# A change to a kernel

A Trainium2 kernel in Tile for eight cores. Each change is traced through the code before it is run; then its result is given, and at the end why.

## The inputs

From the reference program:

~~~python
kernel_name = 'mk_early_fusion_d1_tok_img768_r4_188ae3'
~~~

The reference program's inputs, by name, type and shape, before any split over the cores:

~~~text
x: bfloat16 [8, 3, 112, 112]
txt: bfloat16 [8, 128, 192]
L0_tok_W: bfloat16 [768, 192]
L0_tok_b: bfloat16 [192]
L0_tok_positions: bfloat16 [1, 192, 14, 14]
L0_tok_cls_embedding: bfloat16 [1, 1, 192]
L0_attn_e: bfloat16 [2, 512, 192]
L0_attn_p: bfloat16 [2, 512, 192]
L0_attn_ln_w: bfloat16 [192]
L0_attn_W_qk: bfloat16 [12, 192]
L0_attn_W_o: bfloat16 [192, 2304]
L0_attn_wte: bfloat16 [50257, 192]
L0_ffn_gate_w: bfloat16 [192, 16]
L0_ffn_gate_b: bfloat16 [16]
L0_ffn_bias: bfloat16 [16]
L0_ffn_Wu: bfloat16 [16, 192, 128]
L0_ffn_bu: bfloat16 [16, 128]
L0_ffn_Wg: bfloat16 [16, 192, 128]
L0_ffn_bg: bfloat16 [16, 128]
L0_ffn_Wd: bfloat16 [16, 128, 192]
L0_ffn_bd: bfloat16 [16, 192]
L0_ffn_sWu: bfloat16 [192, 128]
L0_ffn_sbu: bfloat16 [128]
L0_ffn_sWg: bfloat16 [192, 128]
L0_ffn_sbg: bfloat16 [128]
L0_ffn_sWd: bfloat16 [128, 192]
L0_ffn_sbd: bfloat16 [192]
~~~

## The kernel

This version passes the check below.

~~~python
import ml_dtypes
import numpy as np
import concourse.tile as tile
from concourse import mybir
from concourse.libnrt import PhysicalAddress, get_dma_mask_from_physical, logical_to_physical_core_id
BF = mybir.dt.bfloat16
F32 = mybir.dt.float32
ACTF = mybir.ActivationFunctionType
ALU = mybir.AluOpType
AX = mybir.AxisListType
ALL = ("core_a", "core_b", "hbm")
GROUPS = [list(range(8))]
ET = mybir.EngineType
ORDERED = {ET.PE, ET.Activation, ET.DVE, ET.Pool, ET.SP}
NI, NT, S, D, H, E, HID = 50, 128, 178, 192, 12, 16, 128
NP = H // 2
HS = S // 2
TW = 192
V = 50257
EPS = 1e-5
BIG = 1e30
ORDER = """
warm.8 dup:D idb_:D emb posc_:P stT:D nr:D embp pwT:A qkt stI:D yT_:D pwI:A qkc:D warm.2 ptT w2a:D w2b:D YHc:A
yI_:D YTc:A YLc:D w2c:D warm.1 ptI hI_:A alot.1:D lTL:A ahit.2:P th.0 YHI_:D lTO:A YHi:D tl.1 ahit.1:P
alot.2:D wh.0:A ahia.3:P tl.0 ahii.1:D wl.1:D lHI:A th.2 ahii.0:P alot.0:A tl.2 ahii.2:D ahia.4:P wh.2:D mk.1
YLi:D lTE:A ahia.5:P st.1 wl.2:D wl.0:A ahit.0:P aloi.1:D aloi.0:D warm.1 si.1 aloa.4:A aloa.3:D wacc.0:P zx.5
nm.1:D mk.0 p1:P st.0 zxc.5:A aloi.2:D mk.5 ex.1:A aloa.5:D si.0 nm.0:D st.5 si.5 lI:D isc rc.1:D ex.0:A
nm.5:D dv.1:D zm.0 wacc.1:P ex.5:A imin:D mk.2 rc.0:D p3:P tu.1 dv.0:D iex.1:A st.2 si.2 tc_.1:D mk.4 st.4
nm.2:D zmc.0:A tu.0 si.4 rc.5:D iex.0:A th.1 dv.5:D ws.0.0 ws.0.4 wh.1:D ws.0.2 ex.2:A nm.4:D zx.3 p2:P irc:D
ws.0.1 tc_.0:D ex.4:A wz idv:D ws.0.3 tu.5 mk.3 zxc.3:D st.3 p4:P tc_.5:A si.3 rc.4:D zm.2 rc.2:D dv.4:D
dv.2:D ws.1.1 ws.1.3 nm.3:D p5:P ws.1.0 ws.1.2 zmc.2:D ex.3:A tu.2 ws.1.4 mx.5 mine_:D zx.1 tc_.2:A zm.1
rc.3:D zxc.1:A dv.3:D ga:P itu zmc.1:D zx.0 itc:D zx.4 zxc.0:A tu.3 zx.2 zxc.4:A tc_.3:D mx.0 zxc.2:A mx.3
wdl.1:P tu.4 evd_:D mx.2 tc_.4:D pav mx.1 every_:P navg_:D mx.4 avm.0 im.5 im.2 im.1 h2_.0:D im.4 im.0 im.3
avm.1 s2.0:D rh.0:A bm h2_.1:D bc:A pw2.0:A s2.1:D rh.1:A rl.0:P hh.0:D warm.3 rt.1 pw2.1:A rt.0 rl.1:D cc2:P
nmr_.0:D rtc:A lt.1 lt.0 hh.1:D ltc:D wdl.0:P ht.1 ht.0 nmr_.1:D pg lb_:D htc:D lg_:D hd.1 gmx:D gex:A hd.6
ld:A g1:D g2:D hd.8 g3:D g4:D hd.5 g5:D g6:D g7:D sl.1:A g8:D sl.6:A g9:D mu.1:D sl.8:A sl.5:A g10:D mu.8:D
warm.3 hd.4 mu.6:D mu.5:D wft hd.2 sl.4:A wtc:D mu.4:D wx.6 wx.3 sl.2:A hd.3 wc.6:A mu.2:D wc.3:A wx.2 wm.6:D
dn.8 sl.3:A wx.7 wp.2:D yb hd.7 wc.7:A mu.3:D dn.2 wm.3:P sl.7:A wx.0 wx.1 hd.0 mu.7:D wc.0:A wc.1:A wm.7:D
dn.3 sl.0:A wm.1:D wx.4 dn.7 mu.0:D wc.4:A dn.1 wm.0:D wx.5 dn.6 wm.4:D wp.5:D dn.0 dn.4 dn.5
"""
def input_shard_spec():
    return {
        "x": (ALL, None, None, None),
        "txt": (ALL, None, None),
        "L0_attn_wte": (None, ALL),
    }
def _consts():
    p = np.arange(128)[:, None]
    loc = p % 64
    wide = np.zeros((128, 228))
    wide[:, NI : NI + 128] = np.eye(128)
    ti = np.arange(64)[None, :]
    s = np.arange(NT)[None, :]
    mi, mt = np.where(ti < NI, 0.0, BIG) + 0 * p, np.where(s <= p, 0.0, BIG)
    mrow = np.concatenate([mt, mi, mi, mt], 1)
    mirow = np.where(ti <= loc, 0.0, BIG)
    return np.concatenate([wide, mrow, mirow], 1).astype(ml_dtypes.bfloat16)
def kernel(tc: tile.TileContext, ins: dict, outs: list) -> None:
    nc = tc.nc
    out = outs[0]
    cdata = _consts()
    ctab = nc.inline_tensor(cdata, name="consts")
    with (
        tc.sbuf_pool(name="per", bufs=1) as per,
        tc.sbuf_pool(name="wk", bufs=2) as wk,
        tc.psum_pool(name="psc", bufs=4) as psc,
        tc.psum_pool(name="pjk", bufs=1) as pjk,
        tc.psum_pool(name="pms", bufs=1) as pms,
        tc.psum_pool(name="pwt", bufs=1) as pwt_,
        tc.psum_pool(name="pac", bufs=1) as pac,
        tc.manual_schedule(engines=ORDERED),
    ):
        def sc(shape, dt=F32):
            return psc.tile(shape, dt, tag="sc", name="sc")
        def ms(shape, dt=F32):
            return pms.tile(shape, dt, tag="ms", name="ms")
        def jk(shape, dt=F32):
            return pjk.tile(shape, dt, tag="jk", name="jk")
        def wb(shape, dt=F32):
            return pwt_.tile(shape, dt, tag="wb", name="wb")
        def acc(shape, dt=F32):
            return pac.tile(shape, dt, tag="ac", name="ac")
        def sb(shape, name, dt=BF):
            return per.tile(shape, dt, name=name)
        xt = sb([112, 800], "xt")
        tokw = sb([112, 8, D], "tokw")
        idb = sb([97, 2, 96], "idb")
        posc = sb([97, 2, NI], "posc")
        cst = sb([128, cdata.shape[1]], "cst")
        txt = sb([128, D], "txt")
        qk = sb([13, D], "qk")
        pos = sb([96, 2, 196], "pos")
        wo = sb([96, 2, H, D], "wo")
        wte = ins["L0_attn_wte"]
        WH = 4704
        wt = sb([128, WH], "wt")
        wt2 = sb([128, 72], "wt2")
        wu = sb([97, E + 1, 2, HID], "wu")
        wg = sb([97, E + 1, 2, HID], "wg")
        wd = sb([128, E + 1, D], "wd")
        bd = sb([128, D], "bd")
        gwb = sb([97, 2, E], "gwb")
        brow = sb([1, E], "brow")
        zeros = sb([128, 512], "zeros")
        nc.vector.memset(zeros[:], 0.0)
        nc.vector.memset(xt[0:32, 0:16], 0.0)
        nc.vector.memset(xt[32:64, :], 0.0)
        nc.vector.memset(tokw[32:64], 0.0)
        ev = sb([1, 8, 24], "ev", F32)
        nc.vector.memset(ev[:], 0.0)
        nc.vector.memset(posc[96:97], 0.0)
        nc.vector.memset(posc[96:97, :, 1:NI], 1.0)
        nc.vector.memset(wt2[:], 0.0)
        nc.vector.memset(bd[:], 0.0)
        tokv = ins["L0_tok_W"][:, :].rearrange("(p h j) d -> h p j d", p=48, h=2)
        for c in range(3):
            nc.sync.dma_start(
                out=xt[16 * c : 16 * c + 16, 16:].rearrange("p (g w) -> p g w", g=7),
                in_=ins["x"][0, c].rearrange("(g p) w -> p g w", g=7),
            )
        nc.gpsimd.dma_start(out=tokw[64:112], in_=tokv[1])
        nc.sync.dma_start(out=tokw[0:48], in_=tokv[0])
        nc.sync.dma_start(out=cst[:, 0:228], in_=ctab[:, 0:228])
        nc.sync.dma_start(out=txt[:], in_=ins["txt"][0])
        nc.gpsimd.dma_start(out=pos[:], in_=ins["L0_tok_positions"][0].rearrange("(j p) a b -> p j (a b)", j=2))
        nc.gpsimd.dma_start(
            out=posc[0:96, :, 0], in_=ins["L0_tok_cls_embedding"][0, 0].rearrange("(j p) -> p j", j=2),
            allow_slow_non_contiguous=True,
        )
        nc.gpsimd.dma_start(out=idb[96:97].rearrange("p j d -> p (j d)"), in_=ins["L0_tok_b"][:].unsqueeze(0))
        nc.sync.dma_start(out=cst[:, 228:], in_=ctab[:, 228:])
        nc.sync.dma_start(out=qk[0:12, 0:D], in_=ins["L0_attn_W_qk"][:, :])
        nc.sync.dma_start(out=qk[12:13, 0:D], in_=ins["L0_attn_ln_w"][:].unsqueeze(0))
        wide = cst[:, 0:228]
        ident = cst[:, NI : NI + 128]
        mrow = cst[:, 228 : 228 + 2 * TW]
        mirow = cst[:, 228 + 2 * TW : 292 + 2 * TW]
        wov = ins["L0_attn_W_o"][:, :].rearrange("(j p) (h e) -> p j h e", j=2, h=H)
        flat = wte[0:50176, :].rearrange("(p r) c -> p (r c)", p=128)
        big, little = [], []
        for g in range(3):
            big.append((wo[:, :, 4 * g : 4 * g + 4, :], wov[:, :, 4 * g : 4 * g + 4, :]))
        WQ = WH // 2
        for k in range(2):
            big.append((wt[:, k * WQ : k * WQ + WQ], flat[:, k * WQ : k * WQ + WQ]))
        little.append((wt2[0:27, :], wte[50176:50257, :].rearrange("(p r) c -> p (r c)", p=27)))
        little.append((gwb[0:96], ins["L0_ffn_gate_w"][:, :].rearrange("(p j) e -> p j e", j=2)))
        little.append((gwb[96:97, 0, :], ins["L0_ffn_gate_b"][:].unsqueeze(0)))
        little.append((brow[:], ins["L0_ffn_bias"][:].unsqueeze(0)))
        for dst, w, b in ((wu, "Wu", "bu"), (wg, "Wg", "bg")):
            little.append((dst[0:96, E], ins["L0_ffn_s" + w][:, :].rearrange("(p j) h -> p j h", j=2)))
            little.append((dst[96:97, E, 0, :], ins["L0_ffn_s" + b][:].unsqueeze(0)))
            little.append((dst[96:97, 0:E, 0, :], ins["L0_ffn_" + b][:, :].unsqueeze(0)))
        little.append((bd[0:E, :], ins["L0_ffn_bd"][:, :]))
        little.append((bd[E : E + 1, :], ins["L0_ffn_sbd"][:].unsqueeze(0)))
        little.append((wd[:, E, :], ins["L0_ffn_sWd"][:, :]))
        for e0 in (0, 8):
            for dst, w in ((wu, "Wu"), (wg, "Wg")):
                big.append((
                    dst[0:96, e0 : e0 + 8].rearrange("p e j h -> p e (j h)"),
                    ins["L0_ffn_" + w][e0 : e0 + 8].rearrange("e (p j) h -> p e (j h)", j=2),
                ))
        for o_, i_ in big[0:5] + little + big[5:]:
            nc.sync.dma_start(out=o_, in_=i_)
        ones = sb([128, 128], "ones")
        nc.vector.memset(ones[:], 1.0)
        ones_r = sb([1, 128], "ones_r", F32)
        nc.vector.memset(ones_r[:], 1.0)
        epsc = sb([128, 2], "epsc", F32)
        nc.vector.memset(epsc[:, 0:1], EPS * EPS)
        nc.vector.memset(epsc[:, 1:2], EPS)
        YL = sb([128, 128 + TW], "YL")
        nc.vector.memset(YL[:, 0:192], 0.0)
        YH = sb([128, TW], "YH")
        nc.vector.memset(YH[:, 0:64], 0.0)
        YTE = sb([128, NT], "YTE")
        YTO = sb([128, NT], "YTO")
        YHI = sb([128, 128], "YHI")
        yI = sb([128, D], "yI")
        hI = sb([128, D], "hI", F32)
        for z in (YTE, YTO, yI, YHI, hI):
            nc.vector.memset(z[:], 0.0)
        PI = sb([128, NP, 128], "PI")
        nc.gpsimd.memset(PI[:], 0.0)
        nreg = sb([128, 2], "nreg", F32)
        for j in range(2):
            nc.gpsimd.iota(
                nreg[:, j : j + 1], pattern=[[0, 1]], base=1 + (1 - j) * NI, channel_multiplier=1,
                allow_small_or_imprecise_dtypes=True,
            )
        hnT = sb([97, 2, S], "hnT")
        nc.vector.memset(hnT[96:97, 0, :], 1.0)
        wT = sb([128, S], "wT")
        nc.vector.memset(wT[:], 0.0)
        nc.vector.memset(wT[0 : E + 1, :], 1.0)
        every = sb([HS, 8, 2 * D], "every")
        def stats(src, n, mv):
            st = wk.tile([128, 6], F32, tag="st", name="st", bufs=4)
            nc.vector.bn_stats(out=st[0:n], in_=src)
            nc.vector.bn_aggr(out=mv, in_=st[0:n])
        ops = {}
        def op(fn):
            ops[fn.__name__] = fn
            return fn
        def copy_on(e, out, in_):
            {"A": nc.scalar.copy, "D": nc.vector.tensor_copy, "P": nc.gpsimd.tensor_copy}[e](out=out, in_=in_)
        def scale_on(e, out, in_, by):
            if e == "A":
                nc.scalar.activation(out=out, in_=in_, func=ACTF.Copy, scale=by)
            elif e == "D":
                nc.vector.tensor_scalar_mul(out=out, in0=in_, scalar1=by)
            else:
                nc.gpsimd.tensor_tensor(out=out, in0=in_, in1=by.to_broadcast(list(in_.shape)), op=ALU.mult)
        T = {}
        nc.scalar.preload_act_table_set("natural_log_exp_and_others")
        yT = sb([128, D], "yT")
        mvT = sb([128, 2], "mvT", F32)
        mvI = sb([NI, 2], "mvI", F32)
        rsT = sb([128, 1], "rsT", F32)
        rsI = sb([NI, 1], "rsI", F32)
        def rstd(out, var, a, k):
            n = out.shape[0]
            nc.scalar.activation(out=out, in_=var, func=ACTF.Ln, scale=a, bias=epsc[0:n, k : k + 1])
            nc.scalar.activation(out=out, in_=out, func=ACTF.Exp, scale=-0.5)
        @op
        def warm(e, n):
            w = jk([128, 512])
            for _ in range(n):
                nc.tensor.matmul(w[:], lhsT=zeros[:, 0:128], rhs=zeros[:], start=True, stop=True)
        @op
        def dup(e):
            nc.vector.tensor_copy(out=xt[64:112, 0:792], in_=xt[0:48, 8:800])
        @op
        def posc_(e):
            for j in range(2):
                nc.gpsimd.tensor_copy(
                    out=posc[0:96, j, 1:NI].rearrange("p (a b) -> p a b", a=7),
                    in_=pos[:, j, :].rearrange("p (a i b k) -> p a i b k", a=7, i=2, k=2)[:, :, 0, :, 0],
                )
        @op
        def stT(e):
            stats(txt[:], 128, mvT[:])
        @op
        def pwT(e):
            rstd(rsT[:], mvT[:, 1:2], 1.0 + EPS, 0)
        @op
        def idb_(e):
            nc.vector.tensor_copy(out=idb[0:96], in_=ident[0:96, 0:96].unsqueeze(1).to_broadcast([96, 2, 96]))
        @op
        def emb(e):
            T["emb"] = sc([NI, D])
            for px in range(8):
                nc.tensor.matmul(
                    T["emb"][:], lhsT=xt[:, px : px + 16 * 49 + 1 : 16], rhs=tokw[:, px, :], start=(px == 0), stop=False
                )
        @op
        def embp(e):
            for j in range(2):
                nc.tensor.matmul(
                    T["emb"][:, 96 * j : 96 * j + 96], lhsT=posc[:, j, :], rhs=idb[:, j, :], start=False, stop=(j == 1)
                )
        @op
        def qkt(e):
            pq = T["pq"] = sc([128, 2, 16], BF)
            nc.tensor.transpose(pq[:, 0, 0:13], qk[:, 0:128], ident[0:13, 0:13])
            for k in range(2):
                nc.tensor.transpose(pq[64 * k : 64 * k + 64, 1, 0:13], qk[:, 128:192], ident[0:13, 0:13])
        @op
        def stI(e):
            stats(T["emb"][:], NI, mvI[:])
        @op
        def pwI(e):
            rstd(rsI[:], mvI[:, 1:2], 1.0 + EPS, 0)
        @op
        def hI_(e):
            copy_on(e, hI[0:NI], T["emb"][:])
        @op
        def yT_(e):
            nc.vector.tensor_scalar(
                out=yT[:], in0=txt[:], scalar1=mvT[:, 0:1], scalar2=rsT[:], op0=ALU.subtract, op1=ALU.mult
            )
        @op
        def yI_(e):
            nc.vector.tensor_scalar(
                out=yI[0:NI], in0=T["emb"][:], scalar1=mvI[:, 0:1], scalar2=rsI[:], op0=ALU.subtract, op1=ALU.mult
            )
        @op
        def ptT(e):
            lo, hi = T["ptl"], T["pth"] = sc([128, 128], BF), sc([128, 128], BF)
            nc.tensor.transpose(lo[:], yT[:, 0:128], ident)
            for k in range(2):
                nc.tensor.transpose(hi[64 * k : 64 * k + 64, :], yT[:, 128:192], ident)
        @op
        def ptI(e):
            pt = T["ptI"] = ms([128, 2, NI], BF)
            nc.tensor.transpose(pt[:, 0, :], yI[0:NI, 0:128], ident[0:NI, 0:NI])
            for k in range(2):
                nc.tensor.transpose(pt[64 * k : 64 * k + 64, 1, :], yI[0:NI, 128:192], ident[0:NI, 0:NI])
        qkT = sb([128, 2, 13], "qkT", F32)
        w2 = sb([128, 2, 12], "w2", F32)
        w2h = sb([128, NP], "w2h", F32)
        @op
        def qkc(e):
            nc.vector.tensor_copy(out=qkT[:], in_=T["pq"][:, :, 0:13])
        @op
        def w2a(e):
            for j in range(2):
                nc.vector.tensor_scalar(
                    out=w2[:, j, :], in0=qkT[:, j, 0:12], scalar1=qkT[:, j, 12:13], scalar2=float(D) ** -0.25,
                    op0=ALU.mult, op1=ALU.mult,
                )
        @op
        def w2b(e):
            nc.vector.scalar_tensor_tensor(out=w2[:], in0=w2[:], scalar=-1.0, in1=w2[:], op0=ALU.mult, op1=ALU.mult)
        @op
        def w2c(e):
            w2v = w2[:, 1, :].rearrange("p (i k) -> p i k", k=2)
            nc.vector.tensor_copy(out=w2h[0:64], in_=w2v[0:64, :, 0])
            nc.vector.tensor_copy(out=w2h[64:128], in_=w2v[64:128, :, 1])
        lnlo, lnhi = qkT[:, 0, 12:13], qkT[:, 1, 12:13]
        YLT = YL[:, 192:320]
        YLE, YLO = YL[:, 0:128], YL[:, 64:192]
        @op
        def YLc(e):
            nc.vector.tensor_copy(out=YLT, in_=T["ptl"][:])
        @op
        def YHc(e):
            nc.scalar.copy(out=YH[:, 64:192], in_=T["pth"][:])
        @op
        def YTc(e):
            nc.scalar.copy(out=YTE[0:64, :], in_=T["pth"][0:64, :])
            nc.scalar.copy(out=YTO[64:128, :], in_=T["pth"][64:128, :])
        @op
        def YLi(e):
            nc.vector.tensor_copy(
                out=YL[:, 0:256].rearrange("p (c t) -> p c t", c=2)[:, :, 0:NI],
                in_=T["ptI"][:, 0, :].unsqueeze(1).to_broadcast([128, 2, NI]),
            )
        @op
        def YHi(e):
            nc.vector.tensor_copy(out=YH[:, 0:NI], in_=T["ptI"][:, 1, :])
        @op
        def YHI_(e):
            nc.vector.tensor_copy(out=YHI[0:64, 0:NI], in_=T["ptI"][0:64, 1, :])
            nc.vector.tensor_copy(out=YHI[64:128, 64 : 64 + NI], in_=T["ptI"][64:128, 1, :])
        wotl = sb([128, H, D], "wotl")
        woth = sb([128, NP, D], "woth")
        zTL = sb([128, NT], "zTL")
        zTE = sb([128, NT], "zTE")
        zTO = sb([128, NT], "zTO")
        zI = sb([128, 192], "zI")
        zHI = sb([128, 128], "zHI")
        @op
        def lTL(e):
            scale_on(e, zTL[:], YLT, lnlo)
        @op
        def lTE(e):
            scale_on(e, zTE[:], YTE[:], lnhi)
        @op
        def lTO(e):
            scale_on(e, zTO[:], YTO[:], lnhi)
        @op
        def lI(e):
            scale_on(e, zI[:], YL[:, 0:192], lnlo)
        @op
        def lHI(e):
            scale_on(e, zHI[:], YHI[:], lnhi)
        @op
        def tl(e, g):
            pw = T["tl", g] = sc([128, 4, 2, 96], BF)
            for k in range(4):
                for j in range(2):
                    nc.tensor.transpose(pw[:, k, j, :], wo[:, j, 4 * g + k, 0:128], ident[0:96, 0:96])
        @op
        def wl(e, g):
            copy_on(e, wotl[:, 4 * g : 4 * g + 4, :], T["tl", g][:].rearrange("p k j f -> p k (j f)"))
        @op
        def th(e, g):
            pw = T["th", g] = sc([128, 2, 2, 96], BF)
            for i in range(2):
                for j in range(2):
                    for k in range(2):
                        nc.tensor.transpose(
                            pw[64 * k : 64 * k + 64, i, j, :], wo[:, j, 4 * g + 2 * i + k, 128:192], ident[0:96, 0:96]
                        )
        @op
        def wh(e, g):
            copy_on(e, woth[:, 2 * g : 2 * g + 2, :], T["th", g][:].rearrange("p k j f -> p k (j f)"))
        alo = sb([128, H, TW], "alo")
        ahi = sb([128, NP, TW], "ahi")
        zt = sb([128, H, D], "zt")
        zi = sb([128, NP, D], "zi")
        wv = wotl[:].rearrange("p (i k) d -> p i k d", k=2)
        av = alo[:].rearrange("p (i k) s -> p i k s", k=2)
        def alo_part(e, i, a, b):
            for h in (2 * i, 2 * i + 1):
                scale_on(e, alo[:, h, a:b], YL[:, 128 + a : 128 + b], w2[:, 0, h : h + 1])
        @op
        def alot(e, i):
            alo_part(e, i, 64, TW)
        @op
        def aloi(e, i):
            alo_part(e, i, 0, 64)
        @op
        def aloa(e, i):
            alo_part(e, i, 0, TW)
        @op
        def ahit(e, i):
            scale_on(e, ahi[:, i, 64:TW], YH[:, 64:TW], w2h[:, i : i + 1])
        @op
        def ahii(e, i):
            scale_on(e, ahi[:, i, 0:64], YH[:, 0:64], w2h[:, i : i + 1])
        @op
        def ahia(e, i):
            scale_on(e, ahi[:, i, :], YH[:], w2h[:, i : i + 1])
        @op
        def mk(e, i):
            T["pr", i] = sc([128, 3, 128])
            nc.tensor.matmul(T["pr", i][:].rearrange("p a b -> p (a b)"), lhsT=ident, rhs=mrow, start=True, stop=False)
        @op
        def st(e, i):
            a, t, u = T["pr", i], alo[:, 2 * i : 2 * i + 2, :], ahi[:, i, :]
            nc.tensor.matmul(a[:, 0:3:2, :], lhsT=YLT, rhs=t[:, :, 64:TW], start=False, stop=False)
            nc.tensor.matmul(a[:, 0, :], lhsT=YTE[:], rhs=u[:, 64:TW], start=False, stop=False)
            nc.tensor.matmul(a[:, 2, :], lhsT=YTO[:], rhs=u[:, 64:TW], start=False, stop=False)
        @op
        def si(e, i):
            a, t, u = T["pr", i], alo[:, 2 * i : 2 * i + 2, :], ahi[:, i, :]
            nc.tensor.matmul(a[:, 1, :], lhsT=YLT, rhs=t[:, :, 0:64], start=False, stop=False)
            nc.tensor.matmul(a[:, 1, 0:64], lhsT=YTE[:], rhs=u[:, 0:64], start=False, stop=False)
            nc.tensor.matmul(a[:, 1, 64:128], lhsT=YTO[:], rhs=u[:, 0:64], start=False, stop=True)
        @op
        def zx(e, i):
            pz = T["zx", i] = sc([128, 2, D])
            nc.tensor.matmul(pz[:], lhsT=zTL[:], rhs=wotl[:, 2 * i : 2 * i + 2, :], start=True, stop=False)
            nc.tensor.matmul(pz[:, 0, :], lhsT=zTE[:], rhs=woth[:, i, :], start=False, stop=False)
            nc.tensor.matmul(pz[:, 1, :], lhsT=zTO[:], rhs=woth[:, i, :], start=False, stop=True)
        @op
        def zxc(e, i):
            copy_on(e, zt[:, 2 * i : 2 * i + 2, :], T["zx", i][:])
        @op
        def zm(e, g):
            pz = T["zm", g] = sc([128, 2, D])
            sl = slice(2 * g, 2 * g + 2)
            nc.tensor.matmul(pz[:], lhsT=zI[:, 0:128], rhs=wv[:, sl, 0, :], start=True, stop=False)
            nc.tensor.matmul(pz[:], lhsT=zI[:, 64:192], rhs=wv[:, sl, 1, :], start=False, stop=False)
            nc.tensor.matmul(pz[:], lhsT=zHI[:], rhs=woth[:, sl, :], start=False, stop=True)
        @op
        def zmc(e, g):
            copy_on(e, zi[:, 2 * g : 2 * g + 2, :], T["zm", g][:])
        def pview(i):
            return T["pr", i][:].rearrange("p a b -> p (a b)").rearrange("p (k t) -> p k t", k=2)
        @op
        def nm(e, i):
            T["nm", i] = wk.tile([128, 2], F32, tag="nm", name="nm", bufs=6)
            nc.vector.tensor_reduce(out=T["nm", i][:], in_=pview(i), axis=AX.X, op=ALU.min)
        @op
        def ex(e, i):
            T["P", i] = wk.tile([128, 2, TW], BF, tag="P", name="P", bufs=6)
            T["l", i] = wk.tile([128, 2], F32, tag="l", name="l", bufs=6)
            for k in range(2):
                nc.scalar.activation(
                    out=T["P", i][:, k, :], in_=pview(i)[:, k, :], func=ACTF.Exp, scale=-1.0,
                    bias=T["nm", i][:, k : k + 1], accum_out=T["l", i][:, k : k + 1],
                )
        @op
        def rc(e, i):
            nc.vector.reciprocal(out=T["l", i][:], in_=T["l", i][:])
        @op
        def dv(e, i):
            for k in range(2):
                scale_on(e, T["P", i][:, k, :], T["P", i][:, k, :], T["l", i][:, k : k + 1])
        @op
        def tu(e, i):
            T["tp", i] = ms([128, 3, 128], BF)
            pf = T["P", i][:].rearrange("p k t -> p (k t)")
            for c in range(3):
                nc.tensor.transpose(T["tp", i][:, c, :], pf[:, 128 * c : 128 * c + 128], ident)
        @op
        def tc_(e, i):
            T["PA", i] = wk.tile([128, 3, 128], BF, tag="PA", name="PA", bufs=6)
            copy_on(e, T["PA", i][:], T["tp", i][:])
        T["fn"] = [0, 0]
        def f_add(j, pairs):
            last = T["fn"][j] == NP
            if T["fn"][j] == 0:
                T["f", j] = (acc, sc)[j]([128, D])
            for n, (l_, r_) in enumerate(pairs):
                nc.tensor.matmul(
                    T["f", j][:], lhsT=l_, rhs=r_, start=(T["fn"][j] == 0 and n == 0),
                    stop=(last and n == len(pairs) - 1),
                )
            T["fn"][j] += 1
        @op
        def mx(e, i):
            PA = T["PA", i]
            f_add(0, [(PA[:, 2 * k, :], zt[:, 2 * i + k, :]) for k in range(2)] + [(PA[:, 1, :], zi[:, i, :])])
        Pi = sb([128, NP, 64], "Pi")
        nmi = sb([128, NP], "nmi", F32)
        li = sb([128, NP], "li", F32)
        @op
        def isc(e):
            pi = T["pi"] = sc([128, NP, 64])
            nc.tensor.matmul(pi[:], lhsT=ident, rhs=mirow.unsqueeze(1).to_broadcast([128, NP, 64]), start=True, stop=False)
            nc.tensor.matmul(pi[:], lhsT=YLE, rhs=av[:, :, 0, 0:64], start=False, stop=False)
            nc.tensor.matmul(pi[:], lhsT=YLO, rhs=av[:, :, 1, 0:64], start=False, stop=False)
            nc.tensor.matmul(pi[:], lhsT=YHI[:], rhs=ahi[:, :, 0:64], start=False, stop=True)
        @op
        def imin(e):
            nc.vector.tensor_reduce(out=nmi[:], in_=T["pi"][:], axis=AX.X, op=ALU.min)
        @op
        def iex(e, h):
            for i in (0, 1, 2) if h == 0 else (3, 4, 5):
                nc.scalar.activation(
                    out=Pi[:, i, :], in_=T["pi"][:, i, :], func=ACTF.Exp, scale=-1.0, bias=nmi[:, i : i + 1],
                    accum_out=li[:, i : i + 1],
                )
        @op
        def irc(e):
            nc.vector.reciprocal(out=li[:], in_=li[:])
        @op
        def idv(e):
            nc.vector.tensor_tensor(
                out=Pi[:], in0=Pi[:], in1=li[:].unsqueeze(2).to_broadcast([128, NP, 64]), op=ALU.mult
            )
        @op
        def itu(e):
            pt = T["it"] = ms([128, NP, NI], BF)
            for i in range(NP):
                for k in range(2):
                    a = slice(64 * k, 64 * k + NI)
                    nc.tensor.transpose(pt[64 * k : 64 * k + 64, i, :], Pi[a, i, :], ident[a, a])
        @op
        def itc(e):
            copy_on(e, PI[:, :, 0:NI], T["it"][:])
        @op
        def im(e, i):
            f_add(1, [(PI[:, i, :], zi[:, i, :])])
        T["wn"] = 0
        @op
        def wacc(e, k):
            nc.gpsimd.dma_start(
                out=wt[:, k * WQ : k * WQ + WQ], in_=flat[:, WH + k * WQ : WH + k * WQ + WQ], accum_op=ALU.add,
                max_dma_last_dim=2352,
            )
        def wmat(rhs, n):
            if T["wn"] == 0:
                T["pwte"] = wb([128, 480])
            nc.tensor.matmul(T["pwte"][:, 0:n], lhsT=ones[:], rhs=rhs, start=(T["wn"] == 0), stop=(T["wn"] == 10))
            T["wn"] += 1
        @op
        def ws(e, k, q):
            a = k * WQ + 480 * q
            b = min(a + 480, k * WQ + WQ)
            wmat(wt[:, a:b], b - a)
        @op
        def wz(e):
            wmat(wt2[:], 72)
        wsum = sb([128, 2, D], "wsum")
        ws6 = sb([128, 6, D], "ws6", F32)
        wh3 = sb([128, 3, D], "wh3", F32)
        mine = sb([1, 24], "mine", F32)
        def padd(o_, a_, b_):
            nc.gpsimd.tensor_tensor(out=o_, in0=a_, in1=b_, op=ALU.add)
        @op
        def p1(e):
            padd(ws6[:], wotl[:, 0:6, :], wotl[:, 6:12, :])
        @op
        def p2(e):
            padd(wh3[:], woth[:, 0:3, :], woth[:, 3:6, :])
        @op
        def p3(e):
            padd(ws6[:, 0:3], ws6[:, 0:3], ws6[:, 3:6])
        @op
        def p4(e):
            padd(wh3[:, 0], wh3[:, 0], wh3[:, 1])
            padd(ws6[:, 0], ws6[:, 0], ws6[:, 1])
        @op
        def p5(e):
            padd(wsum[:, 1], wh3[:, 0], wh3[:, 2])
            padd(wsum[:, 0], ws6[:, 0], ws6[:, 2])
        @op
        def wdl(e, k):
            nc.gpsimd.dma_start(
                out=wd[:, 8 * k : 8 * k + 8, :], in_=ins["L0_ffn_Wd"][8 * k : 8 * k + 8].rearrange("e p d -> p e d")
            )
        @op
        def mine_(e):
            nc.vector.tensor_reduce(
                out=mine[:], in_=T["pwte"][0:1, :].rearrange("p (g c) -> p c g", c=24), axis=AX.X, op=ALU.add
            )
        @op
        def every_(e):
            nc.gpsimd.memset(every[:], 0.0)
        @op
        def ga(e):
            cc = T["cc"]
            cc.remote_dma_broadcast_einops(ev[:], mine[:], remote_sem=cc.sems[0], repeat="R p f -> S p R f")
            cc.wait_inc(cc.sems[0], 16, acquire=[ev[:]])
            T["cc1"].__exit__(None, None, None)
        @op
        def cc2(e):
            T["cc2"] = tc.collective(replica_groups=GROUPS, shared_outs=[every[:]], sems=1)
            T["cc"] = T["cc2"].__enter__()
        evd = sb([1, 256], "evd")
        navg = sb([128, 2], "navg")
        rows = sb([128, 3, E], "rows", F32)
        bias, gcs, gbr = rows[:, 0, :], rows[:, 1, :], rows[:, 2, :]
        @op
        def nr(e):
            nc.vector.reciprocal(out=nreg[:], in_=nreg[:])
        @op
        def evd_(e):
            evf = ev[:].rearrange("p r f -> p (r f)")
            nc.vector.tensor_copy(out=evd[:, 0:192], in_=evf)
            nc.vector.tensor_copy(out=evd[:, 192:256], in_=evf[:, 128:192])
        @op
        def pav(e):
            T["pav"] = sc([128, 2])
            for j in range(2):
                nc.tensor.matmul(
                    T["pav"][:, j : j + 1], lhsT=evd[:, 128 * j : 128 * j + 128], rhs=ones[0:1, 0:1], start=True, stop=True
                )
        @op
        def navg_(e):
            nc.vector.tensor_scalar_mul(out=navg[:], in0=T["pav"][:], scalar1=-1.0 / V)
        @op
        def avm(e, j):
            f_add(j, [(navg[:, k : k + 1].to_broadcast([128, 128]), wsum[:, k, :]) for k in range(2)])
        @op
        def bm(e):
            pb = T["pb"] = sc([128, 3, E])
            nc.tensor.matmul(pb[:, 0, :], lhsT=ones[0:1, :], rhs=brow[:], start=True, stop=True)
            for dj in range(2):
                nc.tensor.matmul(pb[:, 1, :], lhsT=ones[0:96, :], rhs=gwb[0:96, dj, :], start=(dj == 0), stop=(dj == 1))
            nc.tensor.matmul(
                pb[:, 2, :], lhsT=ident[0:97, 96:97].to_broadcast([97, 128]), rhs=gwb[:, 0, :], start=True, stop=True
            )
        @op
        def bc(e):
            nc.scalar.copy(out=rows[:], in_=T["pb"][:])
        h2 = sb([128, 2, D], "h2", F32)
        hnh = sb([128, 2, D], "hnh")
        h2h = sb([128, 2, D], "h2h")
        h2l = sb([128, 2, D], "h2l")
        hTh = sb([96, 2, S], "hTh")
        hTl = sb([96, 2, S], "hTl")
        mv2 = sb([128, 2, 2], "mv2", F32)
        rs2 = sb([128, 2], "rs2", F32)
        nmr = sb([128, 2], "nmr", F32)
        hr = sb([HS, 2, D], "hr", F32)
        @op
        def h2_(e, j):
            nc.vector.scalar_tensor_tensor(
                out=h2[:, j, :], in0=T["f", j][:], scalar=nreg[:, j : j + 1], in1=(txt, hI)[j][:],
                op0=ALU.mult, op1=ALU.add,
            )
            n, a = ((128, NI), (NI, 0))[j]
            for t in range(2):
                nc.sync.dma_start(out=hr[a // 2 : (a + n) // 2, t, :], in_=h2[t:n:2, j, :])
        @op
        def s2(e, j):
            stats(h2[:, j, :], 128, mv2[:, j, :])
        @op
        def pw2(e, j):
            rstd(rs2[:, j : j + 1], mv2[:, j, 1:2], 1.0, 1)
        @op
        def hh(e, j):
            nc.vector.tensor_scalar(
                out=hnh[:, j, :], in0=h2[:, j, :], scalar1=mv2[:, j, 0:1], scalar2=rs2[:, j : j + 1],
                op0=ALU.subtract, op1=ALU.mult,
            )
        @op
        def nmr_(e, j):
            nc.vector.scalar_tensor_tensor(
                out=nmr[:, j : j + 1], in0=mv2[:, j, 0:1], scalar=-1.0, in1=rs2[:, j : j + 1], op0=ALU.mult, op1=ALU.mult
            )
        @op
        def rh(e, j):
            copy_on(e, h2h[:, j], h2[:, j])
        @op
        def rl(e, j):
            eng = {"D": nc.vector, "P": nc.gpsimd}[e]
            eng.tensor_tensor(out=h2l[:, j], in0=h2[:, j], in1=h2h[:, j], op=ALU.subtract)
        def turn_hn(key, src, j, pool):
            if j == 1:
                T[key] = pool([96, 2, S], BF)
            a, n = (0, NI) if j else (NI, 128)
            for dj in range(2):
                nc.tensor.transpose(T[key][:, dj, a : a + n], src[0:n, j, dj:D:2], ident[0:n, 0:n])
        @op
        def ht(e, j):
            turn_hn("ht", hnh, j, sc)
        @op
        def htc(e):
            copy_on(e, hnT[0:96], T["ht"][:])
        @op
        def lt(e, j):
            turn_hn("lt", h2l, j, wb)
        @op
        def ltc(e):
            copy_on(e, hTl[:], T["lt"][:])
        @op
        def rt(e, j):
            turn_hn("rt", h2h, j, sc)
        @op
        def rtc(e):
            copy_on(e, hTh[:], T["rt"][:])
        @op
        def pg(e):
            pg = T["pg"] = wb([128, 2, E])
            for j, a in ((0, NI), (1, 0)):
                sl = slice(a, a + 128)
                for n, src in enumerate((hTh, hTl)):
                    for dj in range(2):
                        nc.tensor.matmul(
                            pg[:, j, :], lhsT=src[:, dj, sl], rhs=gwb[0:96, dj, :], start=(n + dj == 0),
                            stop=(n + dj == 2),
                        )
        lg = sb([128, 2, E], "lg", F32)
        lb = sb([128, 2, E], "lb", F32)
        @op
        def lb_(e):
            for j in range(2):
                nc.vector.scalar_tensor_tensor(
                    out=lb[:, j], in0=gcs, scalar=nmr[:, j : j + 1], in1=gbr, op0=ALU.mult, op1=ALU.add
                )
        @op
        def lg_(e):
            for j in range(2):
                nc.vector.scalar_tensor_tensor(
                    out=lg[:, j], in0=T["pg"][:, j, :], scalar=rs2[:, j : j + 1], in1=lb[:, j], op0=ALU.mult, op1=ALU.add
                )
        gm = sb([128, 2], "gm", F32)
        ge = sb([128, 2, E], "ge", F32)
        gs = sb([128, 2], "gs", F32)
        scr = sb([128, 2, E], "scr", F32)
        sbi = sb([128, 2, E], "sbi", F32)
        grp = sb([128, 2, 8], "grp", F32)
        top = sb([128, 2, 8], "top", F32)
        pen = sb([128, 2, 8], "pen", F32)
        smk = sb([128, 2, E], "smk", F32)
        top2 = sb([128, 2, 8], "top2", F32)
        msk = sb([128, 2, E], "msk", F32)
        wf = sb([128, 2, E], "wf")
        @op
        def gmx(e):
            nc.vector.tensor_reduce(out=gm[:], in_=lg[:], axis=AX.X, op=ALU.max, negate=True)
        @op
        def gex(e):
            for j in range(2):
                nc.scalar.activation(
                    out=ge[:, j], in_=lg[:, j], func=ACTF.Exp, bias=gm[:, j : j + 1], accum_out=gs[:, j : j + 1]
                )
        @op
        def g1(e):
            nc.vector.reciprocal(out=gs[:], in_=gs[:])
        @op
        def g2(e):
            nc.vector.tensor_tensor(
                out=scr[:], in0=ge[:], in1=gs[:].unsqueeze(2).to_broadcast([128, 2, E]), op=ALU.mult
            )
        @op
        def g3(e):
            nc.vector.tensor_tensor(
                out=sbi[:], in0=scr[:], in1=bias.unsqueeze(1).to_broadcast([128, 2, E]), op=ALU.add
            )
        @op
        def g4(e):
            sv = sbi[:].rearrange("p t (g k) -> p t g k", k=2)
            nc.vector.tensor_tensor(out=grp[:], in0=sv[:, :, :, 0], in1=sv[:, :, :, 1], op=ALU.add)
        @op
        def g5(e):
            for t in range(2):
                nc.vector.max(out=top[:, t, :], in_=grp[:, t, :])
        @op
        def g6(e):
            nc.vector.tensor_tensor(out=pen[:], in0=grp[:], in1=top[:, :, 3:4].to_broadcast([128, 2, 8]), op=ALU.is_lt)
        @op
        def g7(e):
            nc.vector.scalar_tensor_tensor(
                out=smk[:].rearrange("p t (g k) -> p (t g) k", k=2),
                in0=pen[:].rearrange("p t g -> p (t g)").unsqueeze(2).to_broadcast([128, 16, 2]),
                scalar=-BIG,
                in1=sbi[:].rearrange("p t (g k) -> p (t g) k", k=2),
                op0=ALU.mult,
                op1=ALU.add,
            )
        @op
        def g8(e):
            for t in range(2):
                nc.vector.max(out=top2[:, t, :], in_=smk[:, t, :])
        @op
        def g9(e):
            nc.vector.tensor_tensor(out=msk[:], in0=smk[:], in1=top2[:, :, 3:4].to_broadcast([128, 2, E]), op=ALU.is_ge)
        @op
        def g10(e):
            nc.vector.scalar_tensor_tensor(out=wf[:], in0=msk[:], scalar=2.5, in1=scr[:], op0=ALU.mult, op1=ALU.mult)
        @op
        def wft(e):
            T["wft"] = wb([E, S], BF)
            nc.tensor.transpose(T["wft"][:, 0:128], wf[:, 1, :], ident)
            nc.tensor.transpose(T["wft"][:, NI:S], wf[:, 0, :], ident)
        @op
        def wtc(e):
            copy_on(e, wT[0:E, :], T["wft"][:])
        @op
        def yb(e):
            a, z = y_next()
            for t in range(2):
                nc.tensor.matmul(T["y"][t][:], lhsT=wT[:, t:S:2], rhs=bd[:], start=a, stop=z)
        su = {}
        EARLY = (1, 4)
        T["yn"] = 0
        def y_next():
            if T["yn"] == 0:
                T["y"] = (acc([HS, D]), ms([HS, D]))
            T["yn"] += 1
            return T["yn"] == 1, T["yn"] == 10
        def wid(i):
            return 1 if i == 8 else 2
        @op
        def hd(e, i):
            w = wid(i)
            if w == 1:
                both = jk([128, 2, S])
                T["u", i], T["g", i] = both[:, 0:1], both[:, 1:2]
            else:
                pools = (acc, ms) if i in EARLY else (sc, sc)
                T["u", i], T["g", i] = [p([128, w, S])[:] for p in pools]
            for dst, wgt in ((T["u", i], wu), (T["g", i], wg)):
                for k in range(w):
                    for dj in range(2):
                        kk = 97 - dj
                        nc.tensor.matmul(
                            dst[:, k, :], lhsT=wgt[0:kk, 2 * i + k, dj, :], rhs=hnT[0:kk, dj, :],
                            start=(dj == 0), stop=(dj == 1),
                        )
        def silu_tile(i):
            su[i] = wk.tile([128, 2, S], BF, tag="su", name="su", bufs=9)
            return su[i][:, 0 : wid(i)]
        @op
        def ld(e):
            nc.scalar.preload_act_table_set("silu_and_others")
        @op
        def sl(e, i):
            nc.scalar.activation(out=silu_tile(i), in_=T["u", i], func=ACTF.Silu)
        @op
        def mu(e, i):
            s_ = su[i][:, 0 : wid(i)]
            nc.vector.tensor_tensor(out=s_, in0=T["g", i], in1=s_, op=ALU.mult)
        @op
        def gc(e, i):
            T["gc", i] = wk.tile([128, 2, S], BF, tag="gc", name="gc", bufs=3)
            nc.scalar.copy(out=T["gc", i][:], in_=T["g", i])
        @op
        def mg(e, i):
            eng = {"D": nc.vector, "P": nc.gpsimd}[e]
            eng.tensor_tensor(out=su[i][:], in0=su[i][:], in1=T["gc", i][:], op=ALU.mult)
        @op
        def wx(e, i):
            T["W", i] = (wb, jk)[i % 2]([128, 2, S])
            for k in range(2):
                x = 2 * i + k
                nc.tensor.matmul(
                    T["W", i][:, k, :], lhsT=ident[:, x : x + 1].to_broadcast([128, 128]), rhs=wT[:], start=True, stop=True
                )
        @op
        def wc(e, i):
            T["wc", i] = wk.tile([128, 2, S], BF, tag="ws", name="ws", bufs=3)
            nc.scalar.copy(out=T["wc", i][:], in_=T["W", i][:])
        @op
        def wm(e, i):
            eng = {"D": nc.vector, "P": nc.gpsimd}[e]
            eng.tensor_tensor(out=su[i][:], in0=su[i][:], in1=T["wc", i][:], op=ALU.mult)
        @op
        def wp(e, i):
            nc.vector.tensor_tensor(out=su[i][:], in0=T["W", i][:], in1=su[i][:], op=ALU.mult)
        @op
        def dn(e, i):
            a, z = y_next()
            for t in range(2):
                for k in range(wid(i)):
                    nc.tensor.matmul(
                        T["y"][t][:], lhsT=su[i][:, k, t:S:2], rhs=wd[:, 2 * i + k, :], start=(a and k == 0),
                        stop=(z and k == wid(i) - 1),
                    )
        T["cc1"] = tc.collective(replica_groups=GROUPS, shared_outs=[ev[:]], sems=1)
        T["cc"] = T["cc1"].__enter__()
        for step in ORDER.split():
            name, _, eng = step.partition(":")
            name, *arg = name.split(".")
            with nc.named_scope(step.partition(":")[0]):
                ops[name](eng, *[int(a) for a in arg])
        cc, y = T["cc"], T["y"]
        o = sb([HS, 2, D], "o")
        for t in range(2):
            nc.vector.tensor_tensor(out=o[:, t], in0=y[t][:], in1=hr[:, t], op=ALU.add)
        of = o[:].rearrange("p j d -> p (j d)")
        recv = cc.sems[0]
        for arm in tc.SwitchCoreId([mybir.EngineType.Pool]):
            phys = int(arm) % 128
            r = arm.logical % 8
            base = arm.logical - r
            cores = [logical_to_physical_core_id(base + q, arm.node_id_4, trn_type="TRN2") for q in range(8)]
            assert cores[r] == phys
            pa = PhysicalAddress.from_phys(cores[0], node_id=arm.node_id_4)
            cc.remote_dma(
                every[:, r, :], of, remote_sem=recv, pid=pa.pnc, routing_id=pa.rid,
                dma_engine_mask=get_dma_mask_from_physical(phys, cores[0]),
            )
            if r == 0:
                total = sum(get_dma_mask_from_physical(q, cores[0]).bit_count() for q in cores)
                cc.wait_inc(recv, total, acquire=[every[:]])
        T["cc2"].__exit__(None, None, None)
        nc.sync.dma_start(out=out[:, :, :].rearrange("b (p j) d -> p b (j d)", j=2), in_=every[:])
~~~

## The check

Each version is built for the chip and then run in the instruction-level simulator with its race detector on. The run must end, and the outputs must be finite and agree with the reference within bounds. A version can fail by a data race, a semaphore race, a deadlock, NaN or inf, wrong values, a read of memory that it has not written, or a refusal by the build. The simulator fills memory that was never written with NaN and refuses most reads of bytes that still belong to an earlier tile. Tile gives a tile its slot at its first write; tiles of one tag take their slots in the order in which the code first writes them, while other ready work may be reordered; a deadlock over slots is found when the kernel is built.

## Change 1, to the kernel above

~~~diff
--- before.py
+++ after.py
@@ -21,22 +21,23 @@
 BIG = 1e30
 ORDER = """
 warm.8 dup:D idb_:D emb posc_:P stT:D nr:D embp pwT:A qkt stI:D yT_:D pwI:A qkc:D warm.2 ptT w2a:D w2b:D YHc:A
-yI_:D YTc:A YLc:D w2c:D warm.1 ptI hI_:A alot.1:D lTL:A ahit.2:P th.0 YHI_:D lTO:A YHi:D tl.1 ahit.1:P
-alot.2:D wh.0:A ahia.3:P tl.0 ahii.1:D wl.1:D lHI:A th.2 ahii.0:P alot.0:A tl.2 ahii.2:D ahia.4:P wh.2:D mk.1
-YLi:D lTE:A ahia.5:P st.1 wl.2:D wl.0:A ahit.0:P aloi.1:D aloi.0:D warm.1 si.1 aloa.4:A aloa.3:D wacc.0:P zx.5
-nm.1:D mk.0 p1:P st.0 zxc.5:A aloi.2:D mk.5 ex.1:A aloa.5:D si.0 nm.0:D st.5 si.5 lI:D isc rc.1:D ex.0:A
-nm.5:D dv.1:D zm.0 wacc.1:P ex.5:A imin:D mk.2 rc.0:D p3:P tu.1 dv.0:D iex.1:A st.2 si.2 tc_.1:D mk.4 st.4
-nm.2:D zmc.0:A tu.0 si.4 rc.5:D iex.0:A th.1 dv.5:D ws.0.0 ws.0.4 wh.1:D ws.0.2 ex.2:A nm.4:D zx.3 p2:P irc:D
-ws.0.1 tc_.0:D ex.4:A wz idv:D ws.0.3 tu.5 mk.3 zxc.3:D st.3 p4:P tc_.5:A si.3 rc.4:D zm.2 rc.2:D dv.4:D
-dv.2:D ws.1.1 ws.1.3 nm.3:D p5:P ws.1.0 ws.1.2 zmc.2:D ex.3:A tu.2 ws.1.4 mx.5 mine_:D zx.1 tc_.2:A zm.1
-rc.3:D zxc.1:A dv.3:D ga:P itu zmc.1:D zx.0 itc:D zx.4 zxc.0:A tu.3 zx.2 zxc.4:A tc_.3:D mx.0 zxc.2:A mx.3
-wdl.1:P tu.4 evd_:D mx.2 tc_.4:D pav mx.1 every_:P navg_:D mx.4 avm.0 im.5 im.2 im.1 h2_.0:D im.4 im.0 im.3
-avm.1 s2.0:D rh.0:A bm h2_.1:D bc:A pw2.0:A s2.1:D rh.1:A rl.0:P hh.0:D warm.3 rt.1 pw2.1:A rt.0 rl.1:D cc2:P
-nmr_.0:D rtc:A lt.1 lt.0 hh.1:D ltc:D wdl.0:P ht.1 ht.0 nmr_.1:D pg lb_:D htc:D lg_:D hd.1 gmx:D gex:A hd.6
-ld:A g1:D g2:D hd.8 g3:D g4:D hd.5 g5:D g6:D g7:D sl.1:A g8:D sl.6:A g9:D mu.1:D sl.8:A sl.5:A g10:D mu.8:D
-warm.3 hd.4 mu.6:D mu.5:D wft hd.2 sl.4:A wtc:D mu.4:D wx.6 wx.3 sl.2:A hd.3 wc.6:A mu.2:D wc.3:A wx.2 wm.6:D
-dn.8 sl.3:A wx.7 wp.2:D yb hd.7 wc.7:A mu.3:D dn.2 wm.3:P sl.7:A wx.0 wx.1 hd.0 mu.7:D wc.0:A wc.1:A wm.7:D
-dn.3 sl.0:A wm.1:D wx.4 dn.7 mu.0:D wc.4:A dn.1 wm.0:D wx.5 dn.6 wm.4:D wp.5:D dn.0 dn.4 dn.5
+YLc:D w2c:D YTc:A alot.2:D alot.1:A ahit.2:P yI_:D ahit.1:P lTE:D warm.3 ptI lTO:D hI_:A ahit.0:P YHI_:D lTL:A
+tl.1 YHi:D alot.0:A lHI:D YLi:D ahii.2:P tl.2 ahii.1:D aloi.0:D ahia.5:P wl.1:A tl.0 aloi.1:D ahia.3:P wl.2:D
+th.2 wl.0:A ahii.0:P lI:D th.0 wh.2:D ahia.4:P mk.0 aloi.2:D st.0 aloa.5:A aloa.4:D wacc.0:P si.0 zx.5 nm.0:D
+aloa.3:A mk.2 p1:P st.2 wh.0:D si.2 zxc.5:D ex.0:A isc nm.2:D zm.0 rc.0:D imin:D ex.2:A mk.1 dv.0:D st.1
+wacc.1:P iex.1:A zmc.0:D si.1 mk.5 st.5 p3:P nm.1:D tu.0 iex.0:A si.5 th.1 rc.2:D mk.4 nm.5:D st.4 ex.1:A si.4
+dv.2:D ws.0.0 nm.4:D ws.0.2 ws.0.1 tc_.0:A wh.1:D ws.0.4 ex.5:A wz rc.1:D mk.3 irc:D dv.1:D p2:P st.3 tu.2
+idv:D si.3 ex.4:A ws.0.3 zm.1 rc.5:D nm.3:D p4:P tc_.2:A dv.5:D zx.3 zmc.1:A rc.4:D ws.1.4 dv.4:D ws.1.1
+ex.3:A ws.1.3 zxc.3:D tu.5 p5:P ws.1.0 tc_.5:D ws.1.2 rc.3:D zm.2 mine_:D itu dv.3:D zmc.2:A zx.0 ga:P itc:D
+mx.5 zxc.0:D tu.3 zx.2 tc_.3:D mx.0 zxc.2:A mx.3 tu.1 im.2 im.5 im.1 tc_.1:D im.3 im.4 im.0 every_:P zx.1
+evd_:D tu.4 pav zxc.1:A zx.4 navg_:D tc_.4:A avm.1 avm.0 zxc.4:A mx.1 h2_.1:D mx.2 s2.1:D rh.1:A mx.4 bm
+h2_.0:D rl.1:P rt.1 pw2.1:A s2.0:D bc:A wdl.1:P rh.0:A warm.1 lt.1 nmr_.1:D rt.0 rl.0:D pw2.0:A cc2:P rtc:D
+lt.0 hh.1:D ld:A nmr_.0:D ltc:D ht.1 lb_:P pg wdl.0:P lg_:D hh.0:A gmx:D gz:D warm.2 ht.0 gex:A htc:D ga1:D
+warm.1 hd.2 ga2:D ga3:D ga4:D hd.6 sl.2:A g1:D g2:D g3:D hd.8 mu.2:D sl.6:A hd.1 g4:D sl.8:A g5:D mu.6:D hd.7
+sl.1:A g6:D mu.8:D g7:D hd.3 g8:D sl.7:A mu.1:D g9:D mu.7:D hd.4 sl.3:A g10:D mu.3:D wft hd.5 sl.4:A wtc:D
+mu.4:D wx.7 wx.0 sl.5:A hd.0 wc.7:A mu.5:D wc.0:A wx.5 wm.7:D dn.8 sl.0:A wx.4 wp.5:D yb dn.7 wc.4:A mu.0:D
+wx.1 wm.4:D wx.2 dn.5 wc.1:A wm.0:D wp.2:D dn.4 wm.1:D wx.3 wx.6 dn.2 wc.3:A wc.6:A dn.1 wm.3:D dn.0 wm.6:D
+dn.3 dn.6
 """
 def input_shard_spec():
     return {
@@ -666,10 +667,15 @@
             rstd(rs2[:, j : j + 1], mv2[:, j, 1:2], 1.0, 1)
         @op
         def hh(e, j):
-            nc.vector.tensor_scalar(
-                out=hnh[:, j, :], in0=h2[:, j, :], scalar1=mv2[:, j, 0:1], scalar2=rs2[:, j : j + 1],
-                op0=ALU.subtract, op1=ALU.mult,
-            )
+            if e == "A":
+                nc.scalar.activation(
+                    out=hnh[:, j, :], in_=h2[:, j, :], func=ACTF.Identity, scale=rs2[:, j : j + 1], bias=nmr[:, j : j + 1]
+                )
+            else:
+                nc.vector.tensor_scalar(
+                    out=hnh[:, j, :], in0=h2[:, j, :], scalar1=mv2[:, j, 0:1], scalar2=rs2[:, j : j + 1],
+                    op0=ALU.subtract, op1=ALU.mult,
+                )
         @op
         def nmr_(e, j):
             nc.vector.scalar_tensor_tensor(
@@ -721,8 +727,9 @@
         lb = sb([128, 2, E], "lb", F32)
         @op
         def lb_(e):
+            eng = {"D": nc.vector, "P": nc.gpsimd}[e]
             for j in range(2):
-                nc.vector.scalar_tensor_tensor(
+                eng.scalar_tensor_tensor(
                     out=lb[:, j], in0=gcs, scalar=nmr[:, j : j + 1], in1=gbr, op0=ALU.mult, op1=ALU.add
                 )
         @op
@@ -746,12 +753,29 @@
         @op
         def gmx(e):
             nc.vector.tensor_reduce(out=gm[:], in_=lg[:], axis=AX.X, op=ALU.max, negate=True)
+        gz_ = sb([128, 2, E], "gz", F32)
+        gt = sb([128, 2, E], "gt", F32)
+        gr = sb([128, 2, E], "gr", F32)
+        @op
+        def gz(e):
+            nc.vector.tensor_tensor(
+                out=gz_[:], in0=lg[:], in1=gm[:].unsqueeze(2).to_broadcast([128, 2, E]), op=ALU.add
+            )
         @op
         def gex(e):
-            for j in range(2):
-                nc.scalar.activation(
-                    out=ge[:, j], in_=lg[:, j], func=ACTF.Exp, bias=gm[:, j : j + 1], accum_out=gs[:, j : j + 1]
-                )
+            nc.scalar.activation(out=gt[:], in_=gz_[:], func=ACTF.Tanh, scale=0.5)
+        @op
+        def ga1(e):
+            nc.vector.tensor_scalar(out=gr[:], in0=gt[:], scalar1=-1.0, scalar2=1.0, op0=ALU.mult, op1=ALU.add)
+        @op
+        def ga2(e):
+            nc.vector.reciprocal(out=gr[:], in_=gr[:])
+        @op
+        def ga3(e):
+            nc.vector.scalar_tensor_tensor(out=ge[:], in0=gt[:], scalar=1.0, in1=gr[:], op0=ALU.add, op1=ALU.mult)
+        @op
+        def ga4(e):
+            nc.vector.tensor_reduce(out=gs[:], in_=ge[:], axis=AX.X, op=ALU.add)
         @op
         def g1(e):
             nc.vector.reciprocal(out=gs[:], in_=gs[:])
~~~

### Trace

1. The diff in order.
 - `ORDER`: every step from the second line on is re-sequenced or moved between engines. It touches tags `sc` (4 banks), `ms`, `jk`, `wb`, `ac` (1 each), and rings `ws` and `su`.
 - `hh`: new ACT branch reading `h2`, `rs2`, `nmr`.
 - `lb_`: may run on Pool, reading `rows` and `nmr`.
 - `gz_`, `gt`, `gr`: three new `[128,2,16]` fp32 tiles.
 - `gex` becomes one Tanh; `gz`, `ga1` to `ga4` are new DVE steps; `gs` is now made by a reduction.

2. Are the operand producers still ahead early on? `YLc`, `w2c`, `YTc` precede `alot.2`, `ahit.2` and `lTE`. `YHi` and `YLi` precede `ahii.2` and `aloi.0`. `YLi` writes YL columns 0-49 and 128-177, while `alot` reads 192-319, so its placement cannot disturb them. For `isc`, the columns 0:64 of all heads come from `aloi.0/1/2` and `aloa.5/4/3`, and of `ahi` from `ahii.2/1/0` and `ahia.5/3/4`; all are listed earlier. `zm.0` needs `lI`, `lHI`, `wh.0`, `wl.0`, `wl.1`: all earlier. `zx.5` needs `wl.2` and `wh.2`; `zm.1` and `zx.3` need `wh.1`; present.

3. Does `sc` ever ask for a fifth bank whose reader comes later?
 - Opening: `emb`, `pq`, `ptl`, `pth` fill four. `tl.1` follows `yI_` and `hI_`; `tl.2` follows `qkc`; `tl.0` follows `YLc`; `th.2` follows `YHc` and `YTc`. `th.0` follows `wl.1`, `mk.0` follows `wl.2`, `zx.5` follows `wl.0`, `mk.2` follows `wh.2`.
 - Middle: `isc` follows `wh.0` and `zxc.5`. `zm.0` follows `ex.0`; `mk.1` has a bank too, since live tiles are pr2, pi, zm0. `mk.5` follows `ex.2`. `th.1` follows `zmc.0` and `iex.0`; `mk.4` takes the other of those two. `mk.3` follows `ex.1` and `wh.1`. `zm.1` and `zx.3` follow `ex.5` and `ex.4`.
 - Late: `im.2` opens `T["f",1]` with zm2, zx0 and zx2 already copied. `zx.1`, `pav`, `zx.4` and `bm` fit beside it. `hd.2` and `hd.6` take four, after `rtc` and `htc`; `hd.7` follows `mu.2`, `hd.3` follows `mu.6`, `hd.5` follows `mu.7`, `hd.0` follows `mu.3`.
 Every release stands earlier, so no backward wait arises.

4. The single-bank tags.
 - `ms`: ptI, tu.0 (after `YLi`), tu.2 after `tc_.0`, tu.5 after `tc_.2`, itu after `tc_.5`, tu.3 after `itc`, tu.1 after `tc_.3`, tu.4 after `tc_.1`, then hd.1, hd.4 after `mu.1`, and y after `mu.4`.
 - `ac`: f0 is read by `h2_.0`, then hd.1, hd.4 after `sl.1`, then y at `dn.8` after `sl.4`.
 - `wb`: pwte read by `mine_`; lt read by `ltc`; pg by `lg_`; wft by `wtc`; W0 by `wc.0`; W4 by `wc.4`; W2 by `wp.2`; then W6.
 - `jk`: warm tiles, hd.8 (read by `sl.8`, `mu.8`), W7, W5 (`wp.5`), W1 (`wc.1`), W3.
 Each next owner is listed after its predecessor's last reader. That closes the slot deadlock question.

5. Do accumulation counters still put start and stop right? For f0: mx.5, mx.0, mx.3, avm.0, mx.1, mx.2, mx.4 gives `fn` 0 through 6, with `last` at 6 = NP. For f1: im.2, 5, 1, 3, 4, 0, then avm.1 at 6. For pwte: 0.0, 0.2, 0.1, 0.4, wz, 0.3, 1.4, 1.1, 1.3, 1.0, 1.2 are eleven; the first covers all 480 columns and stop falls at 10. For y: dn.8, yb, dn.7, 5, 4, 2, 1, 0, 3, 6 are ten, matching `T["yn"] == 10`. The Trainium skill's PSUM page says the first matmul clears the bank's bits; each group here has its own bank.

6. Are the sums' operands made before use? mx.5 needs `zxc.5`, `zmc.2`, `tc_.5`; mx.4 needs `zxc.4`, `tc_.4`; both `avm` steps follow `navg_` and `p5`. `p2` follows `wh.1` and `p4` follows `p2` and `p3`. `dv` precedes each `tu`, and `rc` precedes each `dv`. Nothing is read unwritten.

7. The second half swaps token blocks. `turn_hn` allocates only at j == 1: `rt.1`, `lt.1`, `ht.1` all precede their j = 0 partners. Does `rh.1` precede `rl.1` and `rt.1`? Yes, and `rh.0` precedes `rl.0` and `rt.0`. The two `h2_` DMAs write `hr` rows 0-24 and 25-88, disjoint.

8. `hh.0:A` reads `nmr[:, 0]`, which the DVE branch never needed. `nmr_.0:D` stands earlier in the order. With nmr = -mean·rstd, `scale*x + bias` equals (x - mean)·rstd. Scale and bias are `[128,1]` pointers, which ACTIVATE accepts.

9. `lb_:P` uses `rows`, `nmr`, `lb`, all in SBUF. The GPSIMD ban on PSUM is therefore untouched; `bc`, `nmr_.1` and `nmr_.0` come first, and `lg_` follows. It sits after `cc2:P`, but compute and `wdl.0` on Pool involve neither `every` nor the collective's semaphore. Whether Pool takes this opcode the Trainium skill does not say.

10. Softmax chain. `gmx` stores the negated maximum, so `gz` gives z ≤ 0, and t = tanh(z/2) lies in [-1, 0]. `ga1` gives 1 - t in [1, 2], so could `ga2` divide by zero? No. `ga3` gives (1+t)/(1-t) = exp(z), and the maximal expert gives exactly 1, so `gs` ≥ 1. Each step's input is written by the step before; `ga4` writes all of `gs` before `g1`. Cancellation in 1 + t costs around 1e-7 absolute, far below typical score gaps; an expert choice could flip only on a near tie.

11. Tables: `ld` now precedes Tanh and Identity, and follows `pw2.0`, the last Ln/Exp. The Trainium skill's ScalarE page says the back end normally puts a load before any activation outside the active set, so a missing Tanh would cost time.

12. Expert tail rings. `su` has nine tiles: 2, 6, 8, 1, 7, 3, 4, 5, 0. `ws` has three: wc.1 follows `wm.7`; wc.3 and wc.6 follow `wm.4`, `wm.0` and `wm.1` as far as needed, since wc.3 needs one free slot and wc.6 a second, and three are released by then. Each `wm`/`wp` follows its `mu`, and each `dn` its scaling, except `dn.8`, which has none and follows `mu.8`.

13. Collectives: `mine_` precedes `ga`; `evd_` follows `ga`; `every_` follows the first exit and precedes `cc2`. Semaphore counts are unchanged. New tiles add 384 bytes per partition.

14. No step led to a failure. The riskiest new access is `hh.0` reading `nmr[:, 0]`, closed by `nmr_.0:D` standing before `hh.0:A`; what remains is Pool's opcode support and a near-tie in gating. The forecast is a pass.

Verdict before the run: it passes the check (chance of passing: 83 in 100).

### Result

The version was refused by the build.

~~~text
ValueError: I-967: Engine Pool is invalid for TensorScalarPtr instruction. Must be DVE. A scalar_tensor_tensor runs only on the Vector engine (DVE), and the compiler refuses the program. Use nc.vector.scalar_tensor_tensor
~~~

## Trying a fix

Step 9 of the trace left open whether Pool takes this opcode, and message I-967 answers it. `lb_:P` picks `nc.gpsimd`, so `eng.scalar_tensor_tensor` becomes a TensorScalarPtr on Pool, which only DVE runs. A multiply and an add by `tensor_tensor`, as in `scale_on` and `padd`, keep `lb_` on Pool.

~~~diff
--- before.py
+++ after.py
@@ -730,7 +730,6 @@
             eng = {"D": nc.vector, "P": nc.gpsimd}[e]
             for j in range(2):
-                eng.scalar_tensor_tensor(
-                    out=lb[:, j], in0=gcs, scalar=nmr[:, j : j + 1], in1=gbr, op0=ALU.mult, op1=ALU.add
-                )
+                eng.tensor_tensor(out=lb[:, j], in0=gcs, in1=nmr[:, j : j + 1].to_broadcast([128, E]), op=ALU.mult)
+                eng.tensor_tensor(out=lb[:, j], in0=lb[:, j], in1=gbr, op=ALU.add)
         @op
         def lg_(e):
~~~

Both new instructions are forms that Pool already runs in this kernel, with a broadcast `[128, 1]` operand and with an output equal to its first input. All operands lie in SBUF, and no tile or semaphore count changes. No other `:P` step reaches `scalar_tensor_tensor`. The refusal may have hidden a fault in the reordered slots or in the Tanh form of the gate, where a near tie could flip an expert; that risk is modest. Chance of passing: 84 in 100.

The patched version passed the check.

The run confirms that the build accepts the two `tensor_tensor` calls on Pool and that the outputs stay within the bounds; the patched version was not run on a chip. The patch cures the fault and keeps `lb_:P`. It gives up only the fused form: four Pool instructions replace two, and each product now passes through `lb`. It adds no order beyond that, and no other printed place needs mending.

## Why change 1 failed

The operation behind `scalar_tensor_tensor` runs only on the Vector engine, whatever memory its operands lie in. This rule, which decides the case, comes from the message of the build. In the earlier kernel the step was `lb_:D` and its body named `nc.vector`, which protected these lines.

On a chip. The build refuses this version, so no program exists and nothing reaches a chip.

The trace in hindsight. Step 9 reached the line and stopped. It checked memory space, producers and neighbours, and left the opcode open. Step 14 repeated "Pool's opcode support" as a leftover and still forecast a pass, so legality was assumed without support.

Three smaller slips did no harm. Step 2 lists `wl.1` among the needs of `zm.0`, which reads only heads 0 to 3 and so needs `wl.0` alone. Step 7 speaks of two `h2_` DMAs, where each of the two steps issues two. Step 10 says that each input is written by the step before, but `ga3` also reads `gt`, which `gex` wrote before `ga1` and `ga2`.

The printed code gave a strong hint. In `scale_on` the "D" arm uses `tensor_scalar_mul` with a pointer scalar, while the Pool arm avoids that form: `nc.gpsimd.tensor_tensor(out=out, in0=in_, in1=by.to_broadcast(list(in_.shape)), op=ALU.mult)`. Every other Pool compute call printed is `tensor_tensor`, `tensor_copy`, `memset` or `iota`, so `lb_` would have been the first with a pointer scalar. That is a warning, not the rule itself.

The refusal left the slot, counter, softmax and collective findings of steps 3 to 5, 10 and 13 unrun in the failing version. The patched version keeps those parts as they were and passed, so the check found no deadlock, no race and no value out of bounds there.

To carry over. When a change moves a step from the Vector engine to Pool, check that the instruction itself is accepted there, not only that its operands are in SBUF: `scalar_tensor_tensor` is refused on Pool. How the code's own Pool arms spell the same arithmetic is a useful hint.
